# A change to a kernel

A Trainium2 kernel in raw Bass. Each change is traced through the code before it is run; then its result is given, and at the end why.

## The inputs

The reference program's inputs, by name, type and shape:

~~~text
x: float32 [3125, 256]
src: int32 [100000]
dst: int32 [100000]
edge_attr_3: float32 [100000, 3]
edge_attr_4: float32 [100000, 4]
edge_attr_8: float32 [100000, 8]
edge_weight: float32 [100000]
L0_gnn_W6: float32 [256, 256]
L0_gnn_b6: float32 [256]
L0_gnn_W7: float32 [256, 256]
L0_gnn_b7: float32 [256]
L0_gnn_Wp: float32 [256, 256]
L0_gnn_bp: float32 [256]
L1_gnn_w1_s: float32 [64, 64]
L1_gnn_w1_v: float32 [64, 64]
L1_gnn_wsc_s: float32 [64, 64]
L1_gnn_wsc_v: float32 [64, 64]
L1_gnn_w2_s: float32 [128, 64]
L1_gnn_w2_v: float32 [128, 64]
L1_gnn_fc_w1: float32 [8, 64]
L1_gnn_fc_w2: float32 [64, 64]
L1_gnn_fc_w3: float32 [64, 256]
L1_gnn_g_s: float32 [64]
L1_gnn_g_v: float32 [64]
L2_gnn_W: float32 [256, 256]
L2_gnn_a_src: float32 [8, 32]
L2_gnn_a_dst: float32 [8, 32]
L2_gnn_edge_W: float32 [256, 3]
L2_gnn_edge_b: float32 [256]
L2_gnn_bias: float32 [256]
L3_gnn_W: float32 [256, 256]
L3_gnn_b: float32 [256]
~~~

## The kernel

This version passes the check below. Parts that the changes do not touch are left out, as marked.

~~~python
from contextlib import ExitStack
import numpy as np
import concourse.bass as bass
from concourse import mybir
F32, I32, BF16 = mybir.dt.float32, mybir.dt.int32, mybir.dt.bfloat16
ALU, ACT, AX = mybir.AluOpType, mybir.ActivationFunctionType, mybir.AxisListType
def up(n, m):
    return -(-n // m) * m
P = 128
N, E, D = 3125, 100000, 256
NB = -(-N // P)
NPAD = NB * P
# ... lines 13 to 17 left out
H, HD = 8, 32
MUL = 64
NCD = up((E + (P - 1) * NB) // P, 8)
GS = 2
NUS = up((E + (GS * P - 1) * NB) // (GS * P), 16)
NCS = NUS * GS
# ... lines 24 to 27 left out
TW = D + H
BIG = float(2.0 ** 100)
EPS0, EPS1 = 1e-12, 1e-5
class Signal:
    def __init__(self, sem):
        self.s, self.base = sem, 0
    def n(self, k):
        return self.base + k
    def over(self, k):
        self.base += k
class Slots:
    def __init__(self, sems):
        self.sems, self.base = sems, [0] * len(sems)
    def s(self, c, ring):
        return self.sems[c % ring]
    def n(self, c, ring):
        return self.base[c % ring] + 16 * (c // ring + 1)
    def over(self, items, ring):
        for c in range(items):
            self.base[c % ring] += 16
class Numbers:
    def __init__(self, eng, regs, row, top):
        self.eng, self.regs, self.row, self.top, self.first = eng, regs, row, top, None
    def at(self, i):
        if self.first != i // 16:
            self.first = i // 16
            self.eng.load(self.regs, self.row[0:1, self.first * 16:self.first * 16 + 16])
        return self.eng.snap(self.regs[i % 16], min_val=0, max_val=self.top)
def program(nc, t, out):
    with ExitStack() as ctx:
        v, a, pe, g, sp = nc.vector, nc.scalar, nc.tensor, nc.gpsimd, nc.sync
# ... lines 59 to 63 left out
        def again(old, count):
            new = Signal(old.s)
            new.over(old.base + count)
            return new
# ... lines 68 to 73 left out
        ps = [ctx.enter_context(nc.psum_tensor(f"bank{i}", [P, 512], F32))[:, :] for i in range(8)]
# ... lines 75 to 97 left out
        ring = sb("ring", 6100)
        wts = sb("wts", 2432)
# ... lines 100 to 103 left out
        def cut(buf, at, n, *dims):
            r = buf[:, at:at + n]
            if len(dims) == 2:
                r = r.rearrange("p (a b) -> p a b", a=dims[0])
            if len(dims) == 3:
                r = r.rearrange("p (a b c) -> p a b c", a=dims[0], b=dims[1])
            return r
# ... lines 111 to 122 left out
        def then_v(ins):
            ins.then_inc(v_step.s, 1)
            v_step.over(1)
            v.wait_ge(v_step.s, v_step.n(0))
# ... lines 127 to 131 left out
        def meet():
            for eng in (v, a, pe, g):
                eng.drain().then_inc(met.s, 1)
# ... lines 135 to 155 left out
        at = [0]
# ... lines 157 to 205 left out
        ones, before = small[:, 0:P], small[:, P:2 * P]
# ... lines 207 to 218 left out
        NBATCH = EJ // BJ
# ... lines 220 to 245 left out
        def lane_rows(name, j0, nj):
# ... lines 247 to 250 left out
            parts = [(0, whole[0:112]), (112, whole[112:127])]
# ... lines 252 to 257 left out
        def prepare_sync():
# ... lines 259 to 265 left out
            sp.dma_start(rec_s_dram[0:P * NCS].rearrange("(p n c) r -> p n (c r)", p=P, n=RS),
                         rows(pad_s, RS, NCS)).then_inc(prefilled.s, 16)
# ... lines 268 to 295 left out
        def prepare_scalar():
# ... lines 297 to 299 left out
            for part in range(QUARTERS):
# ... lines 301 to 303 left out
                a.copy(stage_s[:, js, S_SH:S_SH + 4], ea4_raw).then_inc(attrs_staged.s, 1)
                a.copy(stage_s[:, js, S_EA:S_EA + 8], ea8_raw).then_inc(attrs_staged.s, 1)
                a.copy(stage_d[:, js, D_EA:D_EA + 3], ea3_raw).then_inc(attrs_staged.s, 1)
                a.copy(stage_d[:, js, D_W], w_raw[:, js]).then_inc(attrs_staged.s, 1)
            for k in range(2):
                for b in range(NBATCH):
                    at_b = k * NBATCH + b
                    for half in range(2):
# ... lines 312 to 314 left out
                        a.copy(lane_hot[half].rearrange("p j e -> p (j e)"), hot_bank[half]).then_inc(lanes_hot.s, 1)
# ... lines 316 to 398 left out
        def start_vector(k, unit, ends):
# ... lines 400 to 403 left out
            v.drain().then_inc(totals.s, 1)
# ... lines 405 to 412 left out
        def rank_vector(k, b):
# ... lines 414 to 419 left out
            v.tensor_tensor(hot_w[at_b % 2], hot_hi[at_b % 2].rearrange("p j (o k) -> p j o k", o=1)
                            .to_broadcast([P, BJ, 3, NB]),
                            w_part[:, :, js].rearrange("p s (j o) -> p j s o", o=1).to_broadcast([P, BJ, 3, NB]),
                            ALU.mult).then_inc(ranked_hot.s, 1)
# ... lines 424 to 430 left out
        def rows_vector(k, b, chunks):
# ... lines 432 to 449 left out
            v.scalar_tensor_tensor(out=row_of[k][:, js], in0=place_lo, scalar=float(chunks), in1=place_hi,
                                   op0=ALU.mult, op1=ALU.add).then_inc(rows_ready.s, 1)
# ... lines 452 to 459 left out
        def prepare_vector():
# ... lines 461 to 463 left out
            v.drain().then_inc(consts.s, 1)
# ... lines 465 to 468 left out
            v.drain().then_inc(consts.s, 1)
# ... lines 470 to 486 left out
            v.drain().then_inc(fields_staged.s, 1)
# ... lines 488 to 524 left out
            v.drain().then_inc(deg_kept.s, 1)
# ... lines 526 to 553 left out
        def mlp_vector():
# ... lines 555 to 558 left out
            v.tensor_scalar(fc3[:, 2 * MUL:3 * MUL], fc3[:, 2 * MUL:3 * MUL], 0.5773502691896258, None,
                            ALU.mult).then_inc(fc_scaled.s, 1)
# ... lines 561 to 633 left out
        def mlp_scalar():
            for n in range(8 * NG + 14):
                c = n - 5
                if c >= 0 and c % 8 == 0 and c // 8 < NG:
# ... lines 638 to 641 left out
                    a.copy(rec_t[:, i % 2, :], ps[0][:, 0:P]).then_inc(rec_kept.s, 1)
# ... lines 643 to 658 left out
                if 0 <= c < NCS:
# ... lines 660 to 667 left out
                    a.copy(w_out[:, c % RW, 2 * MUL:D], ps[5 + c % 3][:, 2 * MUL:D]).then_inc(w_kept.s, 1)
# ... lines 669 to 736 left out
        def linear_keep(b):
# ... lines 738 to 740 left out
            a.copy(turned[:, b % 4, :], ps[b % 4][:, 0:D]).then_inc(col_kept.s, 1)
# ... lines 742 to 755 left out
        hot_made, din_picked, normed = signal("hot_made"), signal("din_picked"), signal("normed")
        norm_squared, norm_rooted = signal("norm_squared"), signal("norm_rooted")
        weighed, summed, added = signal("weighed"), signal("summed"), signal("added")
        RG = 24
# ... lines 760 to 787 left out
        def rows_vector_parts():
            for f in range(4):
# ... lines 790 to 804 left out
                v.drain().then_inc(rows_split.s, 1)
# ... lines 806 to 840 left out
        def first_vector():
# ... lines 842 to 851 left out
            for n in range(NCD + 16):
                c = n - 2
                if 0 <= c < NCD and c % 8 == 0:
# ... lines 855 to 857 left out
                    v.tensor_tensor(dst_hot[i % 3], rows(iota, 8, P), lanes(recd3[:, 8 * i:8 * i + 8, D_DL], 8, P),
                                    ALU.is_equal).then_inc(hot_made.s, 1)
                c = n - 3
                if 0 <= c < NCD:
                    i = c // 8
                    if c % 8 == 0:
                        v.wait_ge(hot_made.s, hot_made.n(i + 1))
                        if i >= 1:
                            v.wait_ge(din_picked.s, din_picked.n(i))
                    ins = v.tensor_tensor(picked[:, c % 8, :], dst_hot[i % 3][:, c % 8, :],
                                          acc[:, bass.ds(blk2.at(c) * P + DIN, P)], ALU.mult)
                    if c % 8 == 7:
                        then_v(ins)
                        v.tensor_reduce(din_e, picked, AX.X, ALU.add).then_inc(din_picked.s, 1)
# ... lines 872 to 874 left out
                        r0, at8 = (8 * i) % RG, root[:, 8 * (i % 2):8 * (i % 2) + 8]
                        then_v(v.tensor_tensor(at8, xg[:, r0:r0 + 8, D], din_e, ALU.mult))
                        v.tensor_scalar(at8, at8, EPS0, None, ALU.add).then_inc(norm_squared.s, 1)
                c = n - 4
                if 0 <= c < NCD and c % 8 == 7:
# ... lines 880 to 883 left out
                    v.tensor_tensor(norm[:, 8 * i:8 * i + 8], at8, recd3[:, 8 * i:8 * i + 8, D_W],
                                    ALU.mult).then_inc(normed.s, 1)
                c = n - 16
                if c >= 0:
# ... lines 888 to 890 left out
                    here = acc[:, bass.ds(blk1.at(c) * D, D)]
                    v.tensor_tensor(here, here, ps[c % 7][:, 0:D], ALU.add).then_inc(added.s, 1)
# ... lines 893 to 926 left out
        gathered.over(NCD, RG)
        weighed.over(NCD)
        summed.over(NCD)
        added.over(NCD)
# ... lines 931 to 945 left out
        def gather_pool(slot, table, index, count, ring_len):
            g.wait_ge(table_out.s, table_out.n(0))
            for c in range(count):
                if c >= ring_len:
                    g.wait_ge(summed.s, summed.n(c - ring_len + 1))
                g.indirect_dma_start(
                    out=slot[:, c % ring_len, :], out_offset=None, in_=table,
                    in_offset=bass.IndirectOffsetOnAxis(ap=index(c), axis=0)).then_inc(gathered.s(c, ring_len), 16)
        def second_vector():
            then_v(v.memset(acc0, 0.0))
            blk = Numbers(v, regs_v, blk_d_row, NB - 1)
            for n in range(NCD + 2):
                if n < NCD:
                    if n >= 4:
                        v.wait_ge(summed.s, summed.n(n - 3))
                    v.tensor_scalar(hot4[:, n % 4, :], iota, recd3[:, n, D_DL:D_DL + 1], norm[:, n:n + 1],
                                    ALU.is_equal, ALU.mult).then_inc(weighed.s, 1)
                c = n - 2
                if c >= 0:
# ... lines 965 to 967 left out
                    here = acc[:, bass.ds(blk.at(c) * D, D)]
                    v.tensor_tensor(here, here, ps[c % 7][:, 0:D], ALU.add).then_inc(added.s, 1)
# ... lines 970 to 978 left out
        recs3 = cut(big, 0, NCS * RS, NCS, RS)
        w1 = wts[0:MUL, 0:2 * MUL]
        wsc = wts[0:MUL, 128:128 + 2 * MUL]
        w2 = wts[:, 256:256 + 2 * MUL]
        gain_s, gain_v = wts[:, 384:384 + MUL], wts[:, 448:448 + MUL]
        def second_sync():
            sp.wait_ge(table_out.s, table_out.n(0))
            sp.dma_start(big[:, 0:NCS * RS], by_rank(rec_s_dram)).then_inc(rec_in.s, 16)
# ... lines 987 to 998 left out
        gathered.over(NCD, R2)
        weighed.over(NCD)
        summed.over(NCD)
        added.over(NCD)
# ... lines 1003 to 1025 left out
        neg_sl = norm[:, 0:NCS]
# ... lines 1027 to 1053 left out
        def y_scalar():
            for b in range(NB):
# ... lines 1056 to 1058 left out
                a.copy(turned1[0:MUL, b % 2, :], ps[b % 2][0:MUL, :]).then_inc(col_kept.s, 1)
        def y_vector():
# ... lines 1061 to 1063 left out
            v.tensor_scalar(neg_sl, sl_s, -1.0, None, ALU.mult).then_inc(keys_kept.s, 1)
            for b in range(NB):
                v.wait_ge(col_product.s, col_product.n(b + 1))
                ins = v.tensor_scalar(acc1[:, b, 0:D], ps[2 + b % 2][:, 0:D], 0.125, None, ALU.mult)
                ins.then_inc(col_ended.s, 1)
            v.wait_ge(col_ended.s, col_ended.n(NB))
            v.drain().then_inc(table_ready.s, 1)
# ... lines 1071 to 1090 left out
        oh1 = [cut(wts, 1408 + 512 * k, 512, 4, P) for k in range(2)]
        scaled_y, reduced, dotted = signal("scaled_y"), signal("reduced"), signal("dotted")
        ew_out = signal("ew_out")
        mixed, mids_v, mids_g = signal("mixed"), signal("mids_v"), signal("mids_g")
        bias = wts[:, 1024:1280]
        w_att = cut(wts, 512, 512, 2, D)
        acol = small[:, 812:816]
        wq_in = again(fc_in, 16 * 18)
        def third_sync():
# ... lines 1100 to 1106 left out
            for c in range(NCS):
                if c >= W1:
                    sp.wait_ge(mixed.s, c - W1 + 1)
                sp.dma_start(w_rows[:, c % W1, :], weights_dram[c]).then_inc(w_rows_in.s(c, W1), 16)
        def vector_part(eng, c):
            m = mid[:, c % 2, :]
            vec = m[:, 0:3 * P].rearrange("p (d s u) -> p d s u", d=3, s=2)
            return eng.tensor_tensor(vec[:, :, 0, :], rows(m[:, 512:576], 3, MUL),
                                     lanes(recs3[:, c, S_SH + 1:S_SH + 4], 3, MUL), ALU.mult)
        def third_pool():
            for n in range(NCS + 6):
                if n < NCS:
                    if n >= RY:
                        g.wait_ge(mixed.s, n - RY + 1)
                    g.indirect_dma_start(
                        out=yg[:, n % RY, MUL:], out_offset=None, in_=y_table,
                        in_offset=bass.IndirectOffsetOnAxis(ap=idx_s[:, n:n + 1], axis=0)
                    ).then_inc(gathered.s(n, RY), 16)
                c = n - 6
                if c >= 0 and c % 2:
                    g.wait_ge(dotted.s, c + 1)
                    if c >= 2:
                        g.wait_ge(summed.s, summed.n(c - 1))
                    vector_part(g, c).then_inc(mids_g.s, 1)
        def third_scalar():
            a.wait_ge(keys_kept.s, 1)
            for n in range(NCS + 7):
                c = n - 7
                if c >= 0:
                    y = yg[:, c % RY, MUL:]
                    a.wait_ge(gathered.s(c, RY), gathered.n(c, RY))
                    if c >= 2:
                        a.wait_ge(reduced.s, c - 1)
# ... lines 1140 to 1142 left out
                    ins.then_inc(scaled_y.s, 1)
                c = n - 5
                if 0 <= c < NCS:
# ... lines 1146 to 1149 left out
                    if c % 4 == 3:
                        then_a(ins)
                        a.activation(hot, hot, ACT.Relu, bias=1.0, scale=-1.0).then_inc(hot_made.s, 1)
        def third_vector():
            then_v(v.memset(acc, 0.0))
            blk = Numbers(v, regs_v, blk_s_row, NB - 1)
            for n in range(NCS + 3):
                c = n
                if c < NCS:
                    w, slot, m = w_rows[:, c % W1, :], yg[:, c % RY, :], mid[:, c % 2, :]
                    vec = m[:, 0:3 * P].rearrange("p (d s u) -> p d s u", d=3, s=2)
                    v.wait_ge(scaled_y.s, c + 1)
                    v.tensor_reduce(slot[:, 0:MUL], dots[:, c % 2, :].rearrange("p (d u) -> p u d", d=3),
                                    AX.X, ALU.add).then_inc(reduced.s, 1)
# ... lines 1164 to 1166 left out
                    v.tensor_tensor(vec[:, :, 1, :], rows(w[:, MUL:2 * MUL], 3, MUL),
                                    slot[:, 2 * MUL:].rearrange("p (d u) -> p d u", d=3), ALU.mult)
                    v.wait_ge(reduced.s, c + 1)
                    v.tensor_tensor(m[:, 448:576], w[:, 2 * MUL:4 * MUL], slot[:, 0:2 * MUL],
                                    ALU.mult).then_inc(dotted.s, 1)
                    v.tensor_tensor(m[:, 384:448], w[:, 0:MUL], slot[:, MUL:2 * MUL],
                                    ALU.mult).then_inc(mixed.s, 1)
                    if c % 2 == 0:
                        v.wait_ge(dotted.s, c + 1)
                        vector_part(v, c).then_inc(mids_v.s, 1)
                c = n - 3
                if c >= 0 and c % GS == GS - 1:
# ... lines 1179 to 1182 left out
                    here = acc[:, bass.ds(blk.at(u) * 512, 512)]
                    v.tensor_tensor(here, here, ps[6 + u % 2], ALU.add).then_inc(added.s, 1)
        def third_tensor():
            for c in range(NCS):
                u = c // GS
                if c % 2:
                    pe.wait_ge(mids_g.s, c // 2 + 1)
                else:
                    pe.wait_ge(mids_v.s, c // 2 + 1)
                pe.wait_ge(mixed.s, c + 1)
                pe.wait_ge(hot_made.s, hot_made.n(c // 4 + 1))
# ... lines 1194 to 1197 left out
        hot_made.over(NCD // 8)
# ... lines 1199 to 1203 left out
        gathered.over(NCS, RY)
        w_rows_in.over(NCS, W1)
        summed.over(NCS)
        added.over(NUS)
        hot_made.over(NCS // 4)
# ... lines 1209 to 1232 left out
        def output_scalar():
            root_scalar(dn)
            for n in range(NB + 2):
                if n < NB:
# ... lines 1237 to 1239 left out
                    a.copy(turned_a[:, n % 2, :], ps[4 * (n % 2)])
                    a.copy(turned_x[0:MUL, n % 2, :], ps[4 * (n % 2) + 1][0:MUL, :]).then_inc(col_kept.s, 1)
# ... lines 1242 to 1252 left out
        def output_vector():
            v.tensor_scalar(dn, deg_s[:, NB:2 * NB], 1.0, None, ALU.max).then_inc(var_ready.s, 1)
            reciprocal_of_root(dn)
            then_v(v.tensor_scalar(dn, dn, float(1.0 / np.sqrt(2.0 * MUL)), None, ALU.mult))
            for b in range(NB):
                v.wait_ge(col_product.s, col_product.n(b + 1))
                then_v(v.tensor_scalar(o1[:, b, :], ps[2 + b % 2][:, 0:D], dn[:, b:b + 1], None, ALU.mult))
                v.scalar_tensor_tensor(out=o1[:, b, :], in0=ps[2 + b % 2][:, D:2 * D], scalar=0.125,
                                       in1=o1[:, b, :], op0=ALU.mult, op1=ALU.add).then_inc(col_ended.s, 1)
            v.wait_ge(squared.s, 2 * NB)
            then_v(v.tensor_scalar(ss[:, 0, :], ss[:, 0, :], 1.0 / MUL, EPS1, ALU.mult, ALU.add))
            v.tensor_scalar(ss[:, 1, :], ss[:, 1, :], 1.0 / (3 * MUL), EPS1, ALU.mult,
                            ALU.add).then_inc(var_ready.s, 1)
            reciprocal_of_root(small[:, 50:50 + 2 * NB])
            for b in range(NB):
                ov = o1[:, b, MUL:D].rearrange("p (d u) -> p d u", d=3)
                xv = x3[:, b, MUL:D].rearrange("p (u d) -> p d u", d=3)
                v.scalar_tensor_tensor(out=o1[:, b, 0:MUL], in0=o1[:, b, 0:MUL], scalar=ss[:, 0, b:b + 1],
                                       in1=gain_s, op0=ALU.mult, op1=ALU.mult)
                then_v(v.scalar_tensor_tensor(out=ov, in0=ov, scalar=ss[:, 1, b:b + 1], in1=rows(gain_v, 3, MUL),
                                              op0=ALU.mult, op1=ALU.mult))
# ... lines 1274 to 1284 left out
        TW3 = 3 * TW
        alpha, amax = cut(acc, 0, NCD * H, NCD, H), cut(acc, NCD * H, NCD * H, NCD, H)
        source = cut(acc, 0, NB * TW, NB, TW)
        big_b = big.bitcast(BF16)
        heads = big_b[:, 0:NB * TW3].rearrange("p (b s k) -> p b s k", b=NB, s=3)
        o = NB * TW3 // 2
        hot_n = big_b[:, 2 * o:2 * o + 3 * 16 * P].rearrange("p (s e) -> p s e", s=3)
# ... lines 1292 to 1297 left out
        wexp = wts[:, 1280:1280 + P].bitcast(BF16)
        step = wts[:, 1408:1408 + P]
        LW2 = D + 2 * H
        w_lin = cut(wts, 1536, 2 * LW2, 2, LW2)
        wq, wq2 = ring[:, 1024:1280], ring[:, 1280:1536]
        piece_left = cut(ring, 1536, 10 * TW, 10, TW)
# ... lines 1304 to 1314 left out
        edges_cleared = again(totals, 2)
# ... lines 1316 to 1344 left out
        def attention_scalar():
            for n in range(NB + 3):
# ... lines 1347 to 1349 left out
                if b >= 0:
                    a.wait_ge(col_product.s, col_product.n(b + 1))
                    a.copy(source[:, b, :], ps[4 + b % 4][:, 0:TW])
                    a.copy(heads[:, b, 0, :], ps[4 + b % 4][:, H:LW2]).then_inc(source_kept.s, 1)
            a.drain().then_inc(table_ready.s, 1)
            a.wait_ge(ends_spread.s, ends_spread.n(1))
            for k, buf in enumerate((first_bc, last_bc)):
                for half in range(2):
                    a.copy(buf[:, half * CH:(half + 1) * CH], ps[2 * k + half][:, 0:CH]).then_inc(ends_kept.s, 1)
        def attention_vector():
# ... lines 1360 to 1363 left out
            v.tensor_scalar(flag0, lanes(first_lane, 1, P)[:, 0, :], 1.0, None, ALU.mult)
            v.tensor_scalar(flag1, lanes(last_lane, 1, P)[:, 0, :], 1.0, None, ALU.mult)
            v.drain().then_inc(ends_flags.s, 1)
# ... lines 1367 to 1373 left out
            v.drain().then_inc(amat_made.s, 1)
# ... lines 1375 to 1379 left out
            v.drain().then_inc(att_kept.s, 1)
# ... lines 1381 to 1392 left out
            for j in range(3):
                rows_j = slice(j * 32, j * 32 + 32)
                then_v(v.tensor_copy(wexp[rows_j, :], wq[rows_j, :]))
                for again_j in range(j):
                    then_v(v.tensor_tensor(wq2[rows_j, :], wq[rows_j, :], wexp[rows_j, :], ALU.subtract))
                    then_v(v.tensor_copy(wexp[rows_j, :], wq2[rows_j, :]))
                    if again_j + 1 < j:
                        then_v(v.tensor_copy(wq[rows_j, :], wq2[rows_j, :]))
        def attention_constants_vector():
            v.tensor_reduce(ones_row, ident[:, 9:9 + 3 * 32].rearrange("p (j k) -> p j k", j=3)[:, :, 0], AX.X, ALU.add)
            for edges in ea_t:
                v.memset(edges, 0.0)
            v.drain()
            for edges in ea_t:
                ins = v.tensor_scalar(edges, edges, ones_row, None, ALU.add)
            v.drain().then_inc(edges_cleared.s, 1)
            v.wait_ge(ends_kept.s, ends_kept.n(4))
            for away, ends in ((off_first, first_bc), (off_last, last_bc)):
                then_v(v.tensor_tensor(away, dst, ends, ALU.not_equal))
                v.tensor_scalar(away, away, -BIG, None, ALU.mult)
            f8, l8 = first_bc[0:H, :], last_bc[0:H, :]
            v.memset(turn_in[:, 0:1], 1.0)
            v.memset(turn_f[:, 0:1], 1.0)
            v.memset(turn_b[:, NCD - 1:NCD], 1.0)
            v.tensor_tensor(turn_in[:, 1:NCD], f8[:, 1:NCD], l8[:, 0:NCD - 1], ALU.not_equal)
            v.tensor_tensor(turn_f[:, 1:NCD], l8[:, 1:NCD], l8[:, 0:NCD - 1], ALU.not_equal)
            then_v(v.tensor_tensor(turn_b[:, 0:NCD - 1], f8[:, 0:NCD - 1], f8[:, 1:NCD], ALU.not_equal))
            for turn in (turn_in, turn_f, turn_b):
                v.tensor_scalar(turn, turn, -BIG, None, ALU.mult)
            v.tensor_scalar(step, iota, -1.0, lane[:, 0:1], ALU.add, ALU.is_equal)
            then_v(v.tensor_scalar(h_of, iota, lane[:, 0:1], None, ALU.is_equal))
            v.tensor_tensor(step, step, h_of, ALU.subtract)
            then_v(v.tensor_reduce(hmask, ident.rearrange("p (c h) -> p h c", h=H), AX.X, ALU.add))
            v.tensor_reduce(cmask, ident.rearrange("p (c h) -> p c h", h=H), AX.X, ALU.add)
            then_v(v.tensor_scalar(step, step, BIG, None, ALU.mult))
            v.drain().then_inc(consts_made.s, 1)
        R3 = 12
        ag = cut(ring, 0, R3 * TW, R3, TW)
        o = R3 * TW
        prod2 = cut(ring, o, 2 * D, 2, D)
        o += 2 * D
        reds = cut(ring, o, 32 * H, 32, H)
        o += 32 * H
        turns = cut(ring, o, 2 * (P + 1), 2, P + 1)
# ... lines 1437 to 1457 stand in the diff
        nodes_spread, enc_kept = again(rows_ready, 2 * NBATCH), again(hot_made, 0)
        def in_batch(i):
            return min(16, NCD - 16 * i)
        attention_sync()
        attention_tensor()
        attention_scalar()
        attention_vector()
        linear_over()
        v.wait_ge(table_out.s, table_out.n(0))
        meet()
        def logits_sync():
            for n in range(-16, NCD):
                if n % 16 == 0:
                    i = n // 16 + 1
# ... lines 1472 to 1483 stand in the diff
                            sp.dma_start(ea_t[i % 2][j * 32:j * 32 + 9, 0:nc_i * P],
                                         ea_dram[:, 16 * i:16 * i + nc_i].rearrange("r c e -> r (c e)")
                                         ).then_inc(ea_in.s(i, 2), 16)
                if n >= 0:
                    sp.wait_ge(gathered.s(n, R3), gathered.n(n, R3))
                    sp.dma_start(rows_spill[n], ag[:, n % R3, H:TW]).then_inc(spill.s(n, R3), 16)
        def logits_pool():
# ... lines 1491 to 1497 stand in the diff
                ).then_inc(gathered.s(n, R3), 16)
# ... lines 1499 to 1538 stand in the diff
                        pe.wait_ge(maxed.s, maxed.n(2 * i + 2))
                        if i >= 1:
                            pe.wait_ge(max_kept.s, max_kept.n(i))
                        pe.transpose(ps[7][:, 0:parts], both[0:parts, i % 2, :], ident[0:parts, 0:parts])
                        pe.wait_ge(picked_ends.s, picked_ends.n(i + 1))
                        pe.matmul(ps[7][0:H, P:P + 32], hmask[0:parts, :], picks[0:parts].rearrange("p s c -> p (s c)"),
                                  start=True, stop=True).then_inc(max_turned.s, 1)
# ... lines 1546 to 1557 stand in the diff
                    parts = chunks * H
                    if n == 16 * i:
                        if i >= 1:
# ... lines 1561 to 1571 stand in the diff
                            a.wait_ge(max_turned.s, max_turned.n(i))
                        a.mul(picks[0:parts, 0, :], cmask[0:parts, :], both[0:parts, i % 2, 0:1])
                        a.mul(picks[0:parts, 1, :], cmask[0:parts, :], both[0:parts, i % 2, P - 1:P]
                              ).then_inc(picked_ends.s, 1)
                    if n == end + 15:
                        a.wait_ge(max_turned.s, max_turned.n(i + 1))
                        a.copy(amax[:, 16 * i:16 * i + chunks, :].rearrange("p c h -> p (c h)"), ps[7][:, 0:parts])
                        a.copy(bwd[:, 16 * i:16 * i + chunks], ps[7][0:H, P:P + chunks])
                        a.copy(fwd[:, 16 * i:16 * i + chunks], ps[7][0:H, P + 16:P + 16 + chunks]
                               ).then_inc(max_kept.s, 1)
        def logits_vector():
            def columns(i):
                v.wait_ge(hot_in.s(i, 3), hot_in.n(i, 3))
                rows_i = hot_n[:, i % 3, 0:in_batch(i) * P]
                v.tensor_scalar(rows_i, rows_i, lane, None, ALU.is_equal).then_inc(hots_made.s, 1)
            for k in range(2):
                v.memset(turns[:, k, P:P + 1], -BIG)
            columns(0)
            for n in range(NCD + 16):
                c = n
# ... lines 1592 to 1633 stand in the diff
                                             forth[0:parts, ::-1], -BIG, ALU.add, ALU.max).then_inc(maxed.s, 1)
        logits_sync()
        logits_pool()
        logits_scalar()
        logits_tensor()
# ... lines 1639 to 1645 stand in the diff
        meet()
        hsrc = cut(big, 0, NB * TW, NB, TW)
        hs = cut(big, NB * TW, RB * D, RB, D)
        o = NB * TW + RB * D
        reach_f, reach_b = big[0:H, o:o + NCD], big[0:H, o + NCD:o + 2 * NCD]
        o += 2 * NCD
        part = cut(big, o, 2 * CH, 2, CH)
        assert o + 2 * CH <= big.shape[1]
        msg = cut(ring, 0, 8 * TW, 8, TW)
        OH3 = 7
        oh3 = [cut(ring, 8 * TW + k * 512, 512, 4, P) for k in range(OH3)]
        assert 8 * TW + OH3 * 512 <= ring.shape[1]
        accs_zeroed, carried, carry_spread = again(lanes_turned, 4 * NBATCH), again(lanes_hot, 4 * NBATCH), again(picks_done, 4 * NBATCH)
        carry_used, lowered = again(counted_used, 2 * NBATCH), again(counted_hot, 2 * NBATCH)
        exps, msgs_v = again(prefix_done, 2 * NBATCH), again(prefix_kept, 2 * NBATCH)
        def sums_sync():
            for c in range(NCD):
                if c >= RB:
                    sp.wait_ge(msgs_v.s, msgs_v.n(c - RB + 1))
                sp.dma_start(hs[:, c % RB, :], rows_spill[c]).then_inc(spill.s(c, RB), 16)
        def weighted_rows(eng, c):
            eng.wait_ge(exps.s, exps.n(c // 4 + 1))
            eng.wait_ge(spill.s(c, RB), spill.n(c, RB))
            if c >= 8:
                eng.wait_ge(summed.s, summed.n(c - 7))
            return eng.tensor_tensor(msg[:, c % 8, 0:D].rearrange("p (h d) -> p h d", h=H),
                                     hs[:, c % RB, :].rearrange("p (h d) -> p h d", h=H),
                                     lanes(msg[:, c % 8, D:TW], H, HD), ALU.mult)
        def sums_pool():
            g.memset(hsrc, 0.0).then_inc(accs_zeroed.s, 1)
        def sums_scalar():
            for n in range(NCD + 6):
                if n < NCD and n % 4 == 0:
# ... lines 1679 to 1684 left out
                    a.activation(hot, hot, ACT.Relu, bias=1.0, scale=-1.0).then_inc(hot_made.s, 1)
                c = n - 6
                if c >= 0 and c % 4 == 3:
# ... lines 1688 to 1691 left out
                    a.activation(msg[:, 4 * (i % 2):4 * (i % 2) + 4, D:TW], alpha[:, 4 * i:4 * i + 4, :],
                                 ACT.Exp).then_inc(exps.s, 1)
        def sums_tensor():
# ... lines 1695 to 1707 left out
            for c in range(NCD):
                pe.wait_ge(hot_made.s, hot_made.n(c // 4 + 1))
# ... lines 1710 to 1712 left out
                pe.matmul(ps[c % 8][:, 0:TW], oh3[c // 4 % OH3][:, c % 4, :], msg[:, c % 8, :],
                          start=True, stop=True).then_inc(summed.s, 1)
        def carry_vector():
# ... lines 1716 to 1721 left out
            v.drain().then_inc(carried.s, 1)
            k = 0
            for half in range(2):
# ... lines 1725 to 1734 left out
                v.tensor_tensor(alpha[:, cs, :], alpha[:, cs, :], amax[:, cs, :], ALU.subtract).then_inc(lowered.s, 1)
        def sums_vector():
            blk = Numbers(v, regs_v, blk_d_row, NB - 1)
            v.wait_ge(accs_zeroed.s, accs_zeroed.n(1))
            for n in range(NCD + 4):
# ... lines 1740 to 1743 left out
                if c >= 0:
# ... lines 1745 to 1747 left out
                    here = big[:, bass.ds(blk.at(c) * TW, TW)]
                    v.tensor_tensor(here, here, ps[c % 8][:, 0:TW], ALU.add).then_inc(added.s, 1)
# ... lines 1750 to 1756 left out
        summed.over(NCD)
        added.over(NCD)
        meet()
        den = ring[:, 0:NB * H].rearrange("p (b h) -> p b h", h=H)
        def attention_end_vector():
            then_v(v.tensor_scalar(den, hsrc[:, :, D:TW], 1e-10, None, ALU.max))
            then_v(v.reciprocal(den, den))
            for b in range(NB):
                o2 = hsrc[:, b, 0:D]
                v.tensor_tensor(o2.rearrange("p (h d) -> p h d", h=H), o2.rearrange("p (h d) -> p h d", h=H),
                                lanes(den[:, b, :], H, HD), ALU.mult)
# ... lines 1768 to 1774 left out
        w3, b3 = cut(wts, 0, 512, 2, D), wts[:, 512:512 + D]
# ... lines 1776 to 1781 left out
        def scaled_vector():
# ... lines 1783 to 1785 left out
            for b in range(NB):
# ... lines 1787 to 1789 left out
                ins = v.tensor_scalar(scaled[:, b, :], scaled[:, b, :], dinv[:, b:b + 1], None, ALU.mult)
            ins.then_inc(table_ready.s, 1)
            then_v(v.memset(acc0, 0.0))
        def fourth_vector():
            blk = Numbers(v, regs_v, blk_s_row, NB - 1)
            for n in range(NCS + 3):
                if n < NCS:
                    if n >= 4:
                        v.wait_ge(summed.s, summed.n(n - 3))
                    v.tensor_scalar(oh4[:, n % 4, :], iota, sl_s[:, n:n + 1], None, ALU.is_equal
                                    ).then_inc(hot_made.s, 1)
                c = n - 3
                if c >= 0 and c % GS == GS - 1:
# ... lines 1803 to 1806 left out
                    here = acc[:, bass.ds(blk.at(u) * D, D)]
                    v.tensor_tensor(here, here, ps[3 + u % 4][:, 0:D], ALU.add).then_inc(added.s, 1)
        def fourth_tensor():
            for c in range(NCS):
                u = c // GS
                pe.wait_ge(hot_made.s, hot_made.n(c + 1))
# ... lines 1813 to 1818 left out
        def end_vector():
            v.wait_ge(added.s, added.n(NUS))
            for b in range(NB):
                then_v(v.tensor_tensor(acc0[:, b, :], acc0[:, b, :], scaled[:, b, :], ALU.add))
                ins = v.scalar_tensor_tensor(out=x3[:, b, :], in0=acc0[:, b, :], scalar=dinv[:, b:b + 1],
                                             in1=x3[:, b, :], op0=ALU.mult, op1=ALU.add)
            then_v(ins)
            layernorm_vector()
            v.drain().then_inc(table_ready.s, 1)
# ... lines 1828 to 1833 left out
        hot_made.over(NCD // 4)
# ... lines 1835 to 1845 left out
        gather_pool(sg, scaled_table, lambda c: idx_s[:, c:c + 1], NCS, R4)
# ... lines 1847 to 1873 left out
~~~

## The check

Each version is built for the chip and then run in the instruction-level simulator with its race detector on. The run must end, and the outputs must be finite and agree with the reference within bounds. A version can fail by a data race, a semaphore race, a deadlock, NaN or inf, wrong values, a read of memory that it has not written, or a refusal by the build. The simulator fills memory that was never written with NaN and refuses most reads of bytes that still belong to an earlier tile.

## Change 1, to the kernel above

~~~diff
--- before.py
+++ after.py
@@ -1437,21 +1437,20 @@
         o += 2 * (P + 1)
         forth = ring[:, o:o + P]
         o += P
-        both = cut(ring, o, 2 * P, 2, P)
-        o += 2 * P
         picks = cut(ring, o, 32, 2, 16)
         o += 32
-        node_of = ring[:, o:o + P]
-        o += P
+        enc = [wts[:, 1536:1536 + 2 * D], ring[:, o:o + 2 * D]]
+        o += 2 * D
+        both, node_of = cut(wts, 1536 + 2 * D, 2 * P, 2, P), wts[:, 1536 + 2 * D + 2 * P:1536 + 2 * D + 3 * P]
         E1 = ring.shape[1] - 8 * P
         assert o <= E1
         ea_t = [edges.bitcast(BF16) for edges in (wts[:, 0:8 * P], ring[:, E1:E1 + 8 * P])]
-        enc = cut(wts, 1536, 3 * D, 3, D)
         RB = 16
         spill = slots("spill", RB)
         hot_in, ea_in = slots("hot_in", 3), slots("ea_in", 2)
-        hots_made, heads_done, enc_done = again(mixed, NCS), again(dotted, NCS), again(reduced, NCS)
-        made_heads, added_logits, reduced_heads = again(scaled_y, NCS), again(mids_v, NUS), again(mids_g, NUS)
+        hots_made, pairs_done, pairs_used = again(mixed, NCS), again(dotted, NCS), again(mids_v, NUS)
+        NPR = NCD // 2
+        head_bank = [ps[b] for b in (0, 1, 2, 6)]
         logits_kept, logits_turned, turns_made = again(rec_turned, NG), again(rec_kept, NG), again(first_done, NG)
         turns_kept, maxed, max_turned = again(first_act, NG), again(second_done, NG), again(second_act, NG)
         picked_ends, max_kept = again(third_done, NCS), again(w_kept, NCS)
@@ -1472,12 +1471,12 @@
                     if i < NBT:
                         nc_i = in_batch(i)
                         if i >= 3:
-                            sp.wait_ge(heads_done.s, heads_done.n(16 * (i - 2)))
+                            sp.wait_ge(pairs_done.s, pairs_done.n(8 * (i - 2) + 1))
                         sp.dma_start(hot_n[:, i % 3, 0:nc_i * P], dl_dram[16 * i:16 * i + nc_i]
                                      .rearrange("(o c) e -> o (c e)", o=1).to_broadcast([P, nc_i * P])
                                      ).then_inc(hot_in.s(i, 3), 16)
                         if i >= 2:
-                            sp.wait_ge(enc_done.s, enc_done.n(16 * (i - 1)))
+                            sp.wait_ge(pairs_done.s, pairs_done.n(8 * (i - 1)))
                         else:
                             sp.wait_ge(edges_cleared.s, edges_cleared.n(1))
                         for j in range(3):
@@ -1491,7 +1490,8 @@
             for n in range(NCD):
                 if n >= R3:
                     g.wait_ge(spill.s(n, R3), spill.n(n - R3, R3))
-                    g.wait_ge(added_logits.s, added_logits.n(n - R3 + 1))
+                    if n % 2 == 0:
+                        g.wait_ge(pairs_used.s, pairs_used.n((n - R3) // 2 + 1))
                 g.indirect_dma_start(
                     out=ag[:, n % R3, :], out_offset=None, in_=att_table,
                     in_offset=bass.IndirectOffsetOnAxis(ap=recd3i[:, n, D_IDX:D_IDX + 1], axis=0)
@@ -1499,40 +1499,48 @@
         def logits_tensor():
             blk = Numbers(pe, regs_t, blk_d_row, NB - 1)
             pe.wait_ge(consts_made.s, consts_made.n(1))
+            def encode(q):
+                i = q // 8
+                if q % 8 == 0:
+                    pe.wait_ge(ea_in.s(i, 2), 3 * ea_in.n(i, 2))
+                if q >= 2:
+                    pe.wait_ge(enc_kept.s, enc_kept.n(q - 1))
+                for c in (2 * q, 2 * q + 1):
+                    ins = pe.matmul(ps[3 + q % 2][:, c % 2 * D:c % 2 * D + D],
+                                    ea_t[i % 2][0:96, c % 16 * P:(c % 16 + 1) * P], wexp[0:96, :], start=True, stop=True)
+                return ins
+            encode(0).then_inc(pairs_done.s, 1)
             for n in range(NCD + 24):
-                c = n
-                if c < NCD:
-                    i, k = c // 16, c % 16
-                    if k == 0:
+                if n < NCD and n % 2 == 0:
+                    i, p = n // 16, n // 2
+                    if p + 1 < NPR:
+                        encode(p + 1)
+                    if n % 16 == 0:
                         pe.wait_ge(hots_made.s, hots_made.n(i + 1))
-                        pe.wait_ge(ea_in.s(i, 2), 3 * ea_in.n(i, 2))
-                    if c >= 3:
-                        pe.wait_ge(added_logits.s, added_logits.n(c - 2))
-                    at = blk.at(c) * TW3
-                    for s in range(3):
-                        ins = pe.matmul(ps[c % 3][:, 0:TW], hot_n[:, i % 3, k * P:(k + 1) * P],
-                                        big_b[:, bass.ds(at + s * TW, TW)], start=(s == 0), stop=(s == 2))
-                    ins.then_inc(heads_done.s, 1)
-                    if c >= 2:
-                        pe.wait_ge(enc_kept.s, enc_kept.n(c - 1))
-                    pe.matmul(ps[3 + c % 2][:, 0:D], ea_t[i % 2][0:96, k * P:(k + 1) * P], wexp[0:96, :],
-                              start=True, stop=True).then_inc(enc_done.s, 1)
-                c = n - 4
+                    if p >= 2:
+                        pe.wait_ge(pairs_used.s, pairs_used.n(p - 1))
+                    for c in (n, n + 1):
+                        at = blk.at(c) * TW3
+                        for s in range(3):
+                            ins = pe.matmul(head_bank[c % 4][:, 0:TW], hot_n[:, i % 3, c % 16 * P:(c % 16 + 1) * P],
+                                            big_b[:, bass.ds(at + s * TW, TW)], start=(s == 0), stop=(s == 2))
+                    ins.then_inc(pairs_done.s, 1)
+                c = n - 10
                 if c >= 0 and c % 16 == 0 and c // 16 < NBT:
                     i = c // 16
                     parts = in_batch(i) * H
                     if i >= 1:
                         pe.wait_ge(turns_kept.s, turns_kept.n(i))
+                        pe.wait_ge(maxed.s, maxed.n(2 * i - 1))
                     pe.wait_ge(nodes_spread.s, nodes_spread.n(i + 1))
-                    pe.matmul(ps[6][0:parts, 0:P], node_of[:, 0:parts], step,
+                    pe.matmul(ps[5][0:parts, P:2 * P], node_of[:, 0:parts], step,
                               start=True, stop=True).then_inc(turns_made.s, 1)
                 for i in range(NBT):
                     end = min(16 * i + 15, NCD - 1)
                     parts = in_batch(i) * H
                     if n == end + 4:
                         pe.wait_ge(logits_kept.s, logits_kept.n(i + 1))
-                        if i >= 1:
-                            pe.wait_ge(maxed.s, maxed.n(2 * i - 1))
+                        pe.wait_ge(turns_kept.s, turns_kept.n(i + 1))
                         pe.transpose(ps[5][0:parts, 0:P], alpha[:, 16 * i:16 * i + parts // H, :]
                                      .rearrange("p c h -> p (c h)"), ident).then_inc(logits_turned.s, 1)
                     if n == end + 12:
@@ -1546,12 +1554,12 @@
         def logits_scalar():
             a.wait_ge(consts_made.s, consts_made.n(1))
             for n in range(NCD + 16):
-                c = n
-                if c < NCD:
-                    a.wait_ge(enc_done.s, enc_done.n(c + 1))
-                    if c >= 3:
-                        a.wait_ge(made_heads.s, made_heads.n(c - 2))
-                    a.activation(enc[:, c % 3, :], ps[3 + c % 2][:, 0:D], ACT.Relu).then_inc(enc_kept.s, 1)
+                if n < NCD and n % 2 == 0:
+                    p = n // 2
+                    a.wait_ge(pairs_done.s, pairs_done.n(p + 1))
+                    if p >= 2:
+                        a.wait_ge(pairs_used.s, pairs_used.n(p - 1))
+                    a.activation(enc[p % 2], ps[3 + p % 2], ACT.Relu).then_inc(enc_kept.s, 1)
                 for i in range(NBT):
                     end = min(16 * i + 15, NCD - 1)
                     chunks = in_batch(i)
@@ -1561,11 +1569,11 @@
                             a.wait_ge(turns_made.s, turns_made.n(i))
                         a.copy(node_of[:, 0:parts].rearrange("p (c h) -> p c h", h=H),
                                lanes(dst[:, 16 * i:16 * i + chunks], chunks, H)).then_inc(nodes_spread.s, 1)
-                    if n == min(16 * i + 6, NCD + 1):
+                    if n == 16 * i + 12:
                         a.wait_ge(turns_made.s, turns_made.n(i + 1))
                         if i >= 2:
                             a.wait_ge(maxed.s, maxed.n(2 * (i - 1)))
-                        a.copy(turns[0:parts, i % 2, 0:P], ps[6][0:parts, 0:P]).then_inc(turns_kept.s, 1)
+                        a.copy(turns[0:parts, i % 2, 0:P], ps[5][0:parts, P:2 * P]).then_inc(turns_kept.s, 1)
                     if n == end + 11:
                         a.wait_ge(maxed.s, maxed.n(2 * i + 2))
                         if i >= 1:
@@ -1592,42 +1600,39 @@
                 if c < NCD:
                     if c % 16 == 8 and c // 16 + 1 < NBT:
                         columns(c // 16 + 1)
-                    hd = ps[c % 3]
-                    v.wait_ge(heads_done.s, heads_done.n(c + 1))
-                    v.wait_ge(enc_kept.s, enc_kept.n(c + 1))
-                    if c >= 2:
-                        v.wait_ge(reduced_heads.s, reduced_heads.n(c - 1))
-                    v.tensor_tensor(prod2[:, c % 2, :], hd[:, 0:D], enc[:, c % 3, :], ALU.mult
-                                    ).then_inc(made_heads.s, 1)
+                    hd, p = head_bank[c % 4], c // 2
+                    if c % 2 == 0:
+                        v.wait_ge(pairs_done.s, pairs_done.n(p + 2))
+                        v.wait_ge(enc_kept.s, enc_kept.n(p + 1))
+                        v.drain()
+                    v.tensor_tensor(prod2[:, c % 2, :], hd[:, 0:D], enc[p % 2][:, c % 2 * D:c % 2 * D + D], ALU.mult)
                     v.wait_ge(gathered.s(c, R3), gathered.n(c, R3))
-                    v.tensor_tensor(alpha[:, c, :], hd[:, D:TW], ag[:, c % R3, 0:H], ALU.add
-                                    ).then_inc(added_logits.s, 1)
-                c = n - 1
-                if 0 <= c < NCD:
-                    v.wait_ge(made_heads.s, made_heads.n(c + 1))
-                    if c >= 32 and c % 16 == 0:
-                        v.wait_ge(logits_kept.s, logits_kept.n(c // 16 - 1))
-                    v.tensor_reduce(reds[:, c % 32, :], prod2[:, c % 2, :].rearrange("p (h d) -> p h d", h=H), AX.X,
-                                    ALU.add).then_inc(reduced_heads.s, 1)
+                    ins = v.tensor_tensor(alpha[:, c, :], hd[:, D:TW], ag[:, c % R3, 0:H], ALU.add)
+                    if c % 2 == 1:
+                        ins.then_inc(pairs_used.s, 1)
+                        v.drain()
+                        if c >= 33 and c % 16 == 1:
+                            v.wait_ge(logits_kept.s, logits_kept.n(c // 16 - 1))
+                        v.tensor_reduce(reds[:, c % 32 - 1:c % 32 + 1, :].rearrange("p c h -> p (c h)"),
+                                        prod2.rearrange("p c (h d) -> p (c h) d", h=H), AX.X, ALU.add)
                 for i in range(NBT):
                     end = min(16 * i + 15, NCD - 1)
                     parts = in_batch(i) * H
                     if n == end + 2:
                         here = alpha[:, 16 * i:end + 1, :]
                         r0 = 16 * (i % 2)
-                        v.wait_ge(reduced_heads.s, reduced_heads.n(end + 1))
-                        v.wait_ge(added_logits.s, added_logits.n(end + 1))
-                        then_v(v.tensor_tensor(here, here, reds[:, r0:r0 + parts // H, :], ALU.add))
+                        v.drain()
+                        v.tensor_tensor(here, here, reds[:, r0:r0 + parts // H, :], ALU.add)
+                        v.drain()
                         v.scalar_tensor_tensor(out=here, in0=here, scalar=0.2, in1=here, op0=ALU.mult,
                                                op1=ALU.max).then_inc(logits_kept.s, 1)
                     if n == end + 8:
                         v.wait_ge(logits_turned.s, logits_turned.n(i + 1))
                         v.wait_ge(turns_kept.s, turns_kept.n(i + 1))
-                        if i >= 1:
-                            v.wait_ge(maxed.s, maxed.n(2 * i))
+                        v.drain()
                         v.tensor_tensor_scan(forth[0:parts, :], turns[0:parts, i % 2, 0:P], ps[5][0:parts, 0:P], -BIG,
                                              ALU.add, ALU.max).then_inc(maxed.s, 1)
-                        v.wait_ge(maxed.s, maxed.n(2 * i + 1))
+                        v.drain()
                         if i >= 2:
                             v.wait_ge(max_turned.s, max_turned.n(i - 1))
                         v.tensor_tensor_scan(both[0:parts, i % 2, ::-1], turns[0:parts, i % 2, P:0:-1],
@@ -1639,7 +1644,7 @@
         attention_constants_vector()
         logits_vector()
         gathered.over(NCD, R3)
-        hot_made.over(NCD)
+        hot_made.over(NPR)
         spill.over(NCD, R3)
         for c in range(R3):
             v.wait_ge(spill.s(c, R3), spill.n(c, R3) - 16)
~~~

### Trace

1. Hunks in order.
 - Layout: `both` and `node_of` move to `wts`; `enc` becomes one half in `wts` and one in `ring`. `pairs_done`, `pairs_used`, `NPR` and `head_bank` = banks 0, 1, 2, 6 are new.
 - Sync: waits on `hot_n` and `ea_t` reuse are recounted.
 - Pool: the `ag` reuse wait is taken only at even n.
 - PE: encoding runs one pair ahead into banks 3/4; heads go in pairs; the turn matmul moves from bank 6 to bank 5, columns P:2P, at n = 16i+10.
 - Scalar: one Relu per pair; the turn copy moves to n = 16i+12.
 - Vector: pairwise products, one reduce per pair, bare drains in place of semaphore waits.
 - End: `hot_made.over(NPR)`.

2. Constants. NCD = up(103175 // 128 = 806, 8) = 808, so NPR = 404. With `in_batch` of 16 there are 51 batches, the last with 8 chunks (800 to 807). TW = 264.

3. Space. Ring: 12·264 = 3168, +512 = 3680, +256 = 3936, +258 = 4194, +128 = 4322, +32 = 4354, +512 = 4866. E1 = 6100 − 1024 = 5076, so `assert o <= E1` holds. `wts`: enc 1536:2048, `both` 2048:2304, `node_of` 2304:2432, ending exactly at the width 2432. `step` ends at 1536 and `wexp` at 1408. `w_lin` (1536:2080) is last read before `meet()`, by its printed place. Could another live buffer sit in ring 4738:4866 or `wts` 2304:2432? The deciding lines 1292 to 1314 are partly left out; no printed line shows one.

4. First writes. `enc` is written by the Relu before the products and `node_of` by `a.copy(node_of...)` before `nodes_spread`. `both` is written by the backward scan before its transpose. Each has a producer under the new name.

5. `pairs_done` counts. `encode(0).then_inc` gives 1; heads of pair p give p+2. Scalar waits p+1 for pair p: p=0 meets encode(0); p=5 meets heads(4), issued after encode(5); p=403 waits 404 = heads(402), after encode(403). The Trainium skill says matmuls complete in program order, so the encoding has landed. Vector waits p+2: for p=403 this is 405, the exact total.

6. Encode banks. `encode(q)` waits `enc_kept.n(q - 1)`, so Relu(q−2) has left bank 3+q%2. Does the second `start=True` in the bank hurt the first half? The skill's PSUM page says bits are cleared, not data, and the first product is complete in one matmul. The two halves occupy 0:256 and 256:512, exactly one bank, and the Relu reads [P,512] into 512 columns.

7. Head banks. Even pairs use 0 and 1, odd pairs 2 and 6. `pairs_used.n(p - 1)` means pair p−2 was added. The increment sits on the odd chunk's add, behind both products and the even add on the strict FIFO of Vector. The same wait on Scalar protects `enc[p % 2]`, whose last reader is the odd product just ahead of that add.

8. Sync. For i=3, `hot_n` slot 0 needs heads through pair 7: count 9 = 8·1+1. For i=2, `ea_t[0]` needs encodings 0..7: count 8 = heads(6), issued after encode(7). For i=50 the counts are 385 (heads 383) and 392 (encode 391 issued before heads 390). Could this lock? At sync n=16(i−1) the needed heads reach chunk n−3 at most, while gathers may run to n+11, and encode(8i) is only needed at PE n = 16i−2. Nothing circular arises.

9. Pool. n=12 waits pairs_used 1, covering chunks 0 and 1; n=13 inherits it and still has its own spill wait. n=14 waits 2. n=806 waits 398, pair 397 = chunks 794 and 795. Slots match.

10. Bank 5. Batch i: PE n=16i+10 waits `maxed.n(2i-1)`, the forward scan of batch i−1, the last reader of columns 0:P. Scalar copies P:2P after `turns_made`. The transpose at 16i+19 waits `turns_kept.n(i + 1)`, so that copy is finished. Vector scans at 16i+23, after `logits_turned`. The removed `maxed` wait before the transpose is implied by PE's own earlier wait. No two engines overlap in bank 5.

11. Does this chain deadlock? PE at 16i+10 needs Vector through 16i+7. Vector there needs heads of pair 8i+3 (PE 16i+6), the transpose of batch i−1 (PE 16i+3) and the turn copy (Scalar 16i−4). Scalar at 16i+12 needs PE 16i+10 and Vector pair 8i+4. PE at that step has issued pair 8i+5, whose encode(8i+6) needs Relu(8i+4), Scalar 16i+8. Each need points backwards.

12. Last batch, i=50, end=807. PE turn matmul 810, transpose 811, Scalar copy 812, Vector logits 809 and scans 815, Scalar muls 818, PE 819, Scalar copies 822. Loops end at 832 (PE), 824 (Scalar) and 824 (Vector); all are reached. PE 811 waits for Scalar 812, which depends only on PE 810.

13. `node_of` reuse: Scalar writes batch i at 16i after `turns_made.n(i)`, from PE 16i−6. `turns[i % 2]` is rewritten after `maxed.n(2 * (i - 1))`, both scans of i−2. These hold.

14. Vector hazards. Even c: drain, which finishes the previous reduce before `prod2` is overwritten. Odd c: product, add, drain, then reduce reads both halves. Is a bare drain an order on one engine? The Trainium skill says drain waits for the engine to go fully idle, and an explicit drain stands between both pairs. `prod2` gives [P,16,32] and `reds` [P,16]. c=1 writes rows 0:2, c=31 rows 30:32, c=33 rows 0:2 after `logits_kept.n(1)`, posted at n=17.

15. Logits and scans. At n=17 the drain follows all reduces of rows 0..15 and adds of chunks 0..15; another drain separates the in-place add from the scaled max. Forward scan, drain, backward scan protects `forth`; the opening drain covers the previous backward read. `both` reuse keeps its `max_turned.n(i - 1)` wait. In each scan the SBUF inputs start at partition 0; the forward one has a single PSUM input.

16. Aliased bases. `mids_v` earlier rose once per even chunk, NCS/2 = NUS, matching `again(mids_v, NUS)`; `dotted` rose NCS. `enc_kept` shares `hot_made` and rises 404 times, matching `over(NPR)`, so the next phase's thresholds stay exact.

17. Weighing. The riskiest new access is the turn matmul in bank 5 beside the transposed logits; `pe.wait_ge(maxed.s, maxed.n(2 * i - 1))` and the `turns_kept` wait close it. The remaining doubt is an unseen resident of the newly used columns. A pass is expected.

Verdict before the run: it passes the check (chance of passing: 85 in 100).

### Result

The version passed the check. It also gave the right result on a Trainium2 chip.

## Why change 1 passed

A near version deadlocked:

~~~text
DeadlockException: Deadlock detected!
simulate(): machine quiescent with 11 timeline(s) still parked — deadlock:
  Core 0: PE waits for ACT, ACT waits for PE.
  Core 0: PE is stuck at I-142415 (EventSemaphore, just before kernel.py:1718): hot_made (Sem170) is 718 and must be >= 1118. ACT I-140386 (Activation, kernel.py:1690) would add 1, but comes 5 instructions after I-140380, where ACT is stuck; 1028 more instructions would add to it.
[cut]
~~~

From that version to this one:

~~~diff
--- before.py
+++ after.py
@@ -1645,5 +1645,5 @@
         logits_vector()
         gathered.over(NCD, R3)
-        hot_made.over(NCD)
+        hot_made.over(NPR)
         spill.over(NCD, R3)
         for c in range(R3):
~~~

The change makes `enc_kept` rise once per pair. It is `again(hot_made, 0)`, so it raises the semaphore of `hot_made`. The Relu under `if n < NCD and n % 2 == 0` posts NCD // 2 = 404 increments, where the old loop posted 808. `hot_made.over(NPR)` moves the base by the same 404. That rule comes from the code: `n(k)` is `base + k`, so the base must move by exactly what was posted.

The near version kept `hot_made.over(NCD)`, and its message fits by count. The earlier overs give 101 + 208 = 309, so PE's first wait, `hot_made.n(c // 4 + 1)` at c = 0, became 309 + 808 + 1 = 1118, the printed threshold. The printed 718 is 309 + 404 + 5, so five one-hot groups of the sums phase had been made. ACT then stopped, likely before the third `ACT.Exp`, which rewrites `msg` slots that PE had not consumed; those wait lines are left out. The remaining 197 groups and the 832 increments of `fourth_vector` make 1029, which matches the named one plus 1028 more. With `NPR`, PE's first threshold is 714, which the first group meets.

The trace in hindsight. The forecast was right. Step 16 decided it: 404 increments on the shared semaphore, matched by `over(NPR)`. Step 12 has a false statement: "which depends only on PE 810". The Scalar turn copy at 812 also waits for `maxed.n(2 * (i - 1))`, 98 for i = 50, and it follows the batch 49 muls at 810, which wait for 100. Vector posts those by n = 807, so no cycle follows. Step 3 rested on left-out lines for other residents of ring 4738:4866 and `wts` 2304:2432. The pass and the right result on the chip settle that doubt for the runs made: no overlap did harm there.

To carry over. When a change alters how often a loop increments a semaphore that a later phase reuses through `again` and `over`, count the increments posted and compare them with the amount by which the base is moved before the first later wait.
